# ScalarE program: issuing the per-pair attention loop and the hand-over to the gated FFN stage

A Trainium2 kernel in raw Bass, reviewed for correctness before it was run.

## The reference

~~~python
import numpy as np
import jax
import jax.numpy as jnp
def _softmax(x, axis=-1):
    return jax.nn.softmax(x, axis=axis)
def _gelu(x):
    return jax.nn.gelu(x, approximate=True)
def _silu(x):
    return jax.nn.silu(x)
def _sigmoid(x):
    return jax.nn.sigmoid(x)
def _layernorm(x, axis=-1, eps=1e-05):
    m = jnp.mean(x, axis=axis, keepdims=True)
    v = jnp.var(x, axis=axis, keepdims=True)
    return (x - m) / jnp.sqrt(v + eps)
def _scatter_add(tgt, idx, src, axis=0):
    return tgt.at[idx].add(src)
def _segment_sum(src, seg, n):
    return jax.ops.segment_sum(src, seg, n)
kernel_name = 'mk_seq_preln_d1_jaxref_r8_87dfdf'
def setup_inputs(seed: int=0):
    np.random.seed(seed)
    _w = jnp.asarray
    def _L0_attn_setup():
        import jax, jax.numpy as jnp
        import numpy as np
        B, N, D = (4, 256, 128)
        H, HD = (16, 64)
        MAX_SEQ = 512
        INNER = H * HD
        def _rope_tables(n, head_dim):
            inv_freq = 1.0 / 10000.0 ** (jnp.arange(0, head_dim, 2, dtype=jnp.float32) / head_dim)
            pos = jnp.arange(n, dtype=jnp.float32)
            ang = pos[:, None] * inv_freq[None, :]
            return (jnp.sin(ang), jnp.cos(ang))
        key = jax.random.key(seed)
        ks = jax.random.split(key, 5)
        s = 0.02
        return {'x': jax.random.normal(ks[0], (B, N, D), dtype=jnp.float32), 'ln_gamma': jnp.ones((D,), jnp.float32), 'ln_beta': jnp.zeros((D,), jnp.float32), 'w_qkv': jax.random.normal(ks[1], (D, 3 * INNER), dtype=jnp.float32) * s, 'w_out': jax.random.normal(ks[2], (INNER, D), dtype=jnp.float32) * s, 'b_out': jnp.zeros((D,), jnp.float32)}
    _L0_attn_in = _L0_attn_setup()
    def _L0_ffn_setup():
        import jax, jax.numpy as jnp
        import numpy as np
        BLOCK = 16
        _GRID = jnp.array([0.0, 0.5, 1.0, 1.5, 2.0, 3.0, 4.0, 6.0], dtype=jnp.float32)
        _MID = jnp.array([0.25, 0.75, 1.25, 1.75, 2.5, 3.5, 5.0], dtype=jnp.float32)
        def fp4_quant_dequant(x):
            shape = x.shape
            xb = x.reshape(shape[:-1] + (shape[-1] // BLOCK, BLOCK))
            scale = jnp.max(jnp.abs(xb), axis=-1, keepdims=True) / 6.0
            scale = jnp.maximum(scale, jnp.float32(1e-12))
            xn = xb / scale
            idx = jnp.searchsorted(_MID, jnp.abs(xn))
            q = _GRID[idx] * jnp.sign(xn) * scale
            return q.reshape(shape)
        def fp4_linear(x, w):
            xq = fp4_quant_dequant(x)
            wq = fp4_quant_dequant(w)
            return jnp.einsum('bsk,nk->bsn', xq, wq)
        key = jax.random.key(seed)
        k1, k2, k3, k4 = jax.random.split(key, 4)
        H, I = (128, 352)
        x = jax.random.normal(k1, (4, 512, H), dtype=jnp.float32)
        w_gate = jax.random.normal(k2, (I, H), dtype=jnp.float32) * 0.02
        w_up = jax.random.normal(k3, (I, H), dtype=jnp.float32) * 0.02
        w_down = jax.random.normal(k4, (H, I), dtype=jnp.float32) * 0.02
        return {'x': x, 'w_gate': w_gate, 'w_up': w_up, 'w_down': w_down}
    _L0_ffn_in = _L0_ffn_setup()
    _d = {'L0_attn_x': _L0_attn_in['x'], 'L0_attn_ln_gamma': _L0_attn_in['ln_gamma'], 'L0_attn_ln_beta': _L0_attn_in['ln_beta'], 'L0_attn_w_qkv': _L0_attn_in['w_qkv'], 'L0_attn_w_out': _L0_attn_in['w_out'], 'L0_attn_b_out': _L0_attn_in['b_out'], 'L0_ffn_w_gate': _L0_ffn_in['w_gate'], 'L0_ffn_w_up': _L0_ffn_in['w_up'], 'L0_ffn_w_down': _L0_ffn_in['w_down']}
    _x0 = _d['L0_attn_x']
    _d['L0_attn_x'] = jax.random.normal(jax.random.fold_in(jax.random.key(seed), 1), (4, 1024, 128), dtype=_x0.dtype)
    del _x0
    return _d
def reference(L0_attn_x, L0_attn_ln_gamma, L0_attn_ln_beta, L0_attn_w_qkv, L0_attn_w_out, L0_attn_b_out, L0_ffn_w_gate, L0_ffn_w_up, L0_ffn_w_down):
    def _L0_attn_ref(x, ln_gamma, ln_beta, w_qkv, w_out, b_out):
        import jax, jax.numpy as jnp
        import numpy as np
        B, N, D = (4, 256, 128)
        H, HD = (16, 64)
        MAX_SEQ = 512
        INNER = H * HD
        def _rope_tables(n, head_dim):
            inv_freq = 1.0 / 10000.0 ** (jnp.arange(0, head_dim, 2, dtype=jnp.float32) / head_dim)
            pos = jnp.arange(n, dtype=jnp.float32)
            ang = pos[:, None] * inv_freq[None, :]
            return (jnp.sin(ang), jnp.cos(ang))
        b, n, d = x.shape
        mu = jnp.mean(x, axis=-1, keepdims=True)
        var = jnp.var(x, axis=-1, keepdims=True)
        xn = (x - mu) / jnp.sqrt(var + 1e-05) * ln_gamma + ln_beta
        qkv = xn @ w_qkv
        q, k, v = jnp.split(qkv, 3, axis=-1)
        def to_heads(t):
            return t.reshape(b, n, H, HD).transpose(0, 2, 1, 3)
        q, k, v = (to_heads(q), to_heads(k), to_heads(v))
        sin, cos = _rope_tables(n, HD)
        sin = sin[None, None]
        cos = cos[None, None]
        half = HD // 2
        def rotate(t):
            t1, t2 = (t[..., :half], t[..., half:])
            return jnp.concatenate([t1 * cos - t2 * sin, t2 * cos + t1 * sin], axis=-1)
        qr, kr = (rotate(q), rotate(k))
        scale = HD ** (-0.5)
        scores = jnp.einsum('bhid,bhjd->bhij', qr, kr) * scale
        probs = jax.nn.softmax(scores, axis=-1)
        out = jnp.einsum('bhij,bhjd->bhid', probs, v)
        out = out.transpose(0, 2, 1, 3).reshape(b, n, INNER)
        return out @ w_out + b_out
    def _L0_ffn_ref(x, w_gate, w_up, w_down):
        import jax, jax.numpy as jnp
        import numpy as np
        BLOCK = 16
        _GRID = jnp.array([0.0, 0.5, 1.0, 1.5, 2.0, 3.0, 4.0, 6.0], dtype=jnp.float32)
        _MID = jnp.array([0.25, 0.75, 1.25, 1.75, 2.5, 3.5, 5.0], dtype=jnp.float32)
        def fp4_quant_dequant(x):
            shape = x.shape
            xb = x.reshape(shape[:-1] + (shape[-1] // BLOCK, BLOCK))
            scale = jnp.max(jnp.abs(xb), axis=-1, keepdims=True) / 6.0
            scale = jnp.maximum(scale, jnp.float32(1e-12))
            xn = xb / scale
            idx = jnp.searchsorted(_MID, jnp.abs(xn))
            q = _GRID[idx] * jnp.sign(xn) * scale
            return q.reshape(shape)
        def fp4_linear(x, w):
            xq = fp4_quant_dequant(x)
            wq = fp4_quant_dequant(w)
            return jnp.einsum('bsk,nk->bsn', xq, wq)
        gate = fp4_linear(x, w_gate)
        y = fp4_linear(x, w_up)
        h = jax.nn.silu(gate) * y
        return fp4_linear(h, w_down)
    x = L0_attn_x
    x = x + _L0_attn_ref(_layernorm(x, axis=-1), L0_attn_ln_gamma, L0_attn_ln_beta, L0_attn_w_qkv, L0_attn_w_out, L0_attn_b_out)
    x = x + _L0_ffn_ref(_layernorm(x, axis=-1), L0_ffn_w_gate, L0_ffn_w_up, L0_ffn_w_down)
    return x
_drawn_inputs = setup_inputs
def setup_inputs(seed=0):
    import zlib
    import numpy as np
    out = dict(_drawn_inputs(seed))
    spreads = {'L0_attn_ln_gamma': (1.0, 0.6),
     'L0_attn_ln_beta': (0.0, 0.473),
     'L0_attn_b_out': (0.0, 0.1)}
    factors = {'L0_attn_w_qkv': 3.289,
     'L0_attn_w_out': 3.333,
     'L0_ffn_w_gate': 5.669,
     'L0_ffn_w_up': 5.512,
     'L0_ffn_w_down': 5.537}
    for name, (base, spread) in spreads.items():
        noise = np.random.default_rng([zlib.crc32(name.encode()), seed]).standard_normal(out[name].shape)
        drawn = base * np.exp(spread * noise) if base else spread * noise
        out[name] = jnp.asarray(drawn.astype(out[name].dtype))
    for name, factor in factors.items():
        out[name] = (out[name] * factor).astype(out[name].dtype)
    return out
~~~

## The kernel before

This version deadlocked:

~~~text
DeadlockException: Deadlock detected!
simulate(): machine quiescent with 17 timeline(s) still parked — deadlock:
  core 0 I-1223: parked on SemWait { wait: SyncWait { sync_type: semaphore, id: 130, ant_name: Some("hi_done"), wait_mode: sem_ge_imm, wait_value: Some(1), wait_reg: None }, receive_overhead_ns: 35 }
  core 0 I-1225: parked on DeviceAcquire { device: Engine { engine: Pool, component: WAIT_STAGE }, role: OTHER, parts: DeviceParts { mask: 65535, mode: 0 } }
  core 0 I-1227: parked on DeviceAcquire { device: Engine { engine: Pool, component: WAIT_STAGE }, role: OTHER, parts: DeviceParts { mask: 65535, mode: 0 } }
  core 0 I-3112: parked on SemWait { wait: SyncWait { sync_type: semaphore, id: 159, ant_name: Some("gu_ps"), wait_mode: sem_ge_imm, wait_value: Some(3), wait_reg: None }, receive_overhead_ns: 8 }
  core 0 I-3114: parked on DeviceAcquire { device: Engine { engine: Activation, component: WAIT_STAGE }, role: OTHER, parts: DeviceParts { mask: 65535, mode: 0 } }
  core 0 I-3116: parked on DeviceAcquire { device: Engine { engine: Activation, component: WAIT_STAGE }, role: OTHER, parts: DeviceParts { mask: 65535, mode: 0 } }
  core 0 I-3118: parked on DeviceAcquire { device: Engine { engine: Activation, component: WAIT_STAGE }, role: OTHER, parts: DeviceParts { mask: 65535, mode: 0 } }
  core 0 I-3120: parked on DeviceAcquire { device: Engine { engine: Activation, component: WAIT_STAGE }, role: OTHER, parts: DeviceParts { mask: 65535, mode: 0 } }
[cut]
~~~

Parts that the change does not touch are left out, as marked.

~~~python
import itertools
from contextlib import ExitStack
import numpy as np
import concourse.bass as bass
from concourse import mybir
F32 = mybir.dt.float32
F32R = mybir.dt.float32r
I32 = mybir.dt.int32
ALU = mybir.AluOpType
ACT = mybir.ActivationFunctionType
AX = mybir.AxisListType
PART = 128
BATCH, TOKENS, D = 4, 1024, 128
HEADS, HD = 16, 64
INNER = HEADS * HD
FFN = 352
BLOCK = 16
EPS = 1e-5
SCALE = HD ** -0.5
TILES = BATCH * TOKENS // PART
TPB = TOKENS // PART
PPB = HEADS // 2
PAIRS = BATCH * PPB
JT = TOKENS // PART
CH = 512
RING = 8
STEPS = 2 * JT
HALF = TPB // 2
SETS = 3
FIRST_KEYS = 2
QUARTER = CH // 2
KSL = [(0, 128), (128, 128), (256, FFN - 256)]
GT = 4
GROUPS = TILES // GT
ROUND_C = 1.5 * 2.0 ** 22
TIES_DOWN = 1.0 - 2.0 ** -22
EXPONENT = 0x7F800000
RSQRT_SEED = 0x5F3759DF
# ... lines 39 to 43 left out
def block_program(nc, ctx, x_d, gamma_d, beta_d, wqkv_d, wout_d, bout_d, wg_d, wu_d, wd_d,
                  cos_d, sin_d, ident_d, sums_d, recips_d, out_d):
    def sb(name, shape, dt=F32):
        return ctx.enter_context(nc.sbuf_tensor(name, shape, dt))
    def sem(name):
        return ctx.enter_context(nc.semaphore(name))
# ... lines 50 to 95 left out
    W_COLS = 6 * D + FFN
# ... lines 97 to 104 left out
    st = [ctx.enter_context(nc.psum_tensor(f"st{i}", [PART, 2, CH], F32)) for i in range(2)]
    mx = ctx.enter_context(nc.psum_tensor("mx", [PART, 2, CH], F32))
    ms = ctx.enter_context(nc.psum_tensor("ms", [PART, CH], F32))
    po = ctx.enter_context(nc.psum_tensor("po", [PART, CH], F32))
# ... lines 109 to 124 left out
    maxcol_done = sem("maxcol_done")
    st_ps, exp_done, pv_ps, key_sum = sem("st_ps"), sem("exp_done"), sem("pv_ps"), sem("key_sum")
    recip_done, norm_done = sem("recip_done"), sem("norm_done")
    sums_out, sums_in, recips_out, recips_in = (sem(n) for n in ("sums_out", "sums_in", "recips_out", "recips_in"))
# ... lines 129 to 137 left out
    UNITS = (
# ... lines 139 to 145 left out
    FIRST, LAST_P = -2, PAIRS
    def batch_unit(P, d):
        if P % PPB == 5 and P < PAIRS - PPB and d in (3, 4):
            return [("X", P // PPB + 1, d - 3)]
        if P % PPB in (5, 6) and PPB < P < PAIRS and d == 7:
            return [("Y", 2 * (P // PPB - 1) + P % PPB - 5, 0)]
        return []
    def units_at(P, d):
        return [(kind, target(P, kind, u), u) for kind, u in UNITS[d]
                if 0 <= target(P, kind, u) < PAIRS] + batch_unit(P, d)
    order = [unit for P in range(FIRST, LAST_P + 1) for d in range(JT) for unit in units_at(P, d)]
    order += [("Y", GROUPS - 2, 0), ("Y", GROUPS - 1, 0)]
# ... lines 158 to 160 left out
    def read_out(engine, unit):
        engine.wait_ge(ms_free, order_of[unit] + 1)
    def keys_added(P, c):
        return (JT - FIRST_KEYS - 1) * (2 * P + c)
    ATTENTION_ROWS = slice(TPB, TILES)
    def batch_rows(b):
        return slice(b * TPB, (b + 1) * TPB)
    def over_pairs(pair, after={}):
        for P in range(FIRST, LAST_P + 1):
            pair(P)
            if P in after:
                after[P]()
# ... lines 173 to 177 left out
    def present(P):
        return 0 <= P < PAIRS
    block = ctx.enter_context(nc.Block())
    @block.sync
    def _(sp):
# ... lines 183 to 228 left out
        def pair(P):
            F, L = P - 1, P + 2
# ... lines 231 to 249 left out
        for b in range(1, BATCH):
            load_x(b)
        over_pairs(pair)
        for g in range(GROUPS):
            sp.wait_ge(y_done, g + 1)
# ... lines 255 to 258 left out
    def _(pool):
# ... lines 260 to 267 left out
        def add_step(P, i):
            c, jt = i // JT, i % JT
            if jt <= FIRST_KEYS:
                return
            wait(pool, exp_done, STEPS * P + i + 1)
            if jt == FIRST_KEYS + 1:
                if P > 0:
                    filled(pool, ("S", P - 1, c))
                first = probs[:, (STEPS * P + i - 1) % RING]
            else:
                pool.wait_ge(key_sum, keys_added(P, c) + jt - FIRST_KEYS - 1)
                first = psum_keys[:, c]
            nc.gpsimd.tensor_tensor(psum_keys[:, c], first, probs[:, (STEPS * P + i) % RING], ALU.add)\
              .then_inc(key_sum, 1)
        chain = [0]
        def link(ins):
# ... lines 284 to 357 left out
                variance(batch_rows(b), TILES + TPB * (b + 1), b + 3)
            if (P % PPB, i) == (3, 1):
                newton(ln_rstd[:, batch_rows(b)], batch_rows(b), b + 3)
                shift(batch_rows(b))
            if (P % PPB, i) == (3, 11):
                y_scales(2 * b)
                y_scales(2 * b + 1)
            if (P % PPB, i) == (4, 1):
                scale_y(2 * b)
            if (P % PPB, i) == (4, 5):
                scale_y(2 * b + 1)
            if (P % PPB, i) in ((5, 4), (6, 4)):
                round_y(2 * b + P % PPB - 5)
        def add_bias(b):
            pool.wait_ge(bout_in, 16)
            pool.wait_ge(xn_done, TPB * (b + 1))
            t = resid[:, b * TPB:(b + 1) * TPB, :]
            nc.gpsimd.tensor_tensor(t, t, bout[:, :].unsqueeze(1).broadcast_to([PART, TPB, D]), ALU.add)\
              .then_inc(bias_added, 1)
        def normalise(F, c):
            pool.wait_ge(recips_in, 32 * (2 * F + c) + 32)
            pool.wait_ge(po_copied, 2 * F + c + 1)
            t = oT[:, F % 2, bass.ts(c, CH)]
            nc.gpsimd.tensor_tensor(t, t, rsum[:, bass.ts(c, CH)], ALU.mult).then_inc(norm_done, 1)
        def rope_add(L, s):
            pool.wait_ge(cos_done, 4 * L + 2 * s + 2)
            pool.wait_ge(swap_in[s], 64 * L + 64)
            nc.gpsimd.tensor_tensor(raw[s], raw[s], swp[s], ALU.add).then_inc(rotated, 1)
        def rope_lo(L, s):
            pool.wait_ge(hi_done, 2 * L + s + 1)
            nc.gpsimd.tensor_tensor(heads[:, L % SETS, s, 1], raw[s], heads[:, L % SETS, s, 0].bitcast(F32), ALU.subtract)\
              .then_inc(lo_done, 1)
        def pair(P):
            F, N, L = P - 1, P + 1, P + 2
            b = (P + 1) // PPB
            for i in range(STEPS):
                if i == 0 and b < BATCH and P == max(PPB * b - 1, 0):
                    add_bias(b)
                if i == 1 and present(N):
                    rope_lo(N, 1)
                if present(P):
                    attention_norm(P, i)
                    ffn_norm(P, i)
                if i == 2 and present(F):
                    normalise(F, 0)
                if i == 7 and present(L):
                    rope_add(L, 0)
                if i == 9 and present(F):
                    normalise(F, 1)
                if i == 11 and present(L):
                    rope_add(L, 1)
                if i == 12 and present(L):
                    rope_lo(L, 0)
                if present(P):
                    add_step(P, i)
        round_weights()
        over_pairs(pair)
        def group(g, q):
            if g < GROUPS - 1:
                round_h(g, q)
        def last_roots():
            variance(batch_rows(BATCH - 1), 2 * TILES, BATCH + 2)
            newton(ln_rstd[:, batch_rows(BATCH - 1)], batch_rows(BATCH - 1), BATCH + 2)
            shift(batch_rows(BATCH - 1))
        def last_scales():
            for g in (GROUPS - 2, GROUPS - 1):
                y_scales(g)
        def last_scaled():
            for g in (GROUPS - 2, GROUPS - 1):
                scale_y(g)
            round_y(GROUPS - 2)
        over_groups(group, {0: last_roots, 1: last_scales, 2: last_scaled, 3: lambda: round_y(GROUPS - 1)})
    @block.scalar
    def _(act):
        act.wait_ge(ln_in, 48)
        for c in range(2):
            act.wait_ge(xnT_ps, c + 1)
            nc.scalar.activation(xnT[:, bass.ts(c, CH)], halves[c], ACT.Identity, bias=beta[:, 0:1],
                                 scale=gamma[:, 0:1]).then_inc(xnT_done, 1)
        def ffn_weights():
            for m, wT in enumerate((wgT, wuT)):
                act.wait_ge(wT_ps, m + 1)
                nc.scalar.activation(wT[:, :], st[1][:, m, 0:FFN], ACT.Copy).then_inc(wT_done, 1)
            act.wait_ge(wT_ps, 3)
            nc.scalar.activation(wdT[:, 0:2, :].rearrange("p c d -> p (c d)"), halves[0][:, 0:2 * D], ACT.Copy)\
              .then_inc(wT_done, 1)
            kn = KSL[2][1]
            nc.scalar.activation(wdT[0:kn, 2, :], halves[0][0:kn, 2 * D:3 * D], ACT.Copy).then_inc(wT_done, 1)
        def normalise_x(b, c):
            act.wait_ge(rstd_done, 1)
            if b > 1:
                filled(act, ("X", b - 1, 1))
            else:
                act.wait_ge(xnT_ps, 2)
            for t in range(HALF * c, HALF * c + HALF):
                j = b * TPB + t
                nc.scalar.activation(xn[:, t, :], resid[:, j, :], ACT.Identity, bias=ln_shift[:, j:j + 1],
                                     scale=ln_rstd[:, j:j + 1]).then_inc(xn_done, 1)
        def normalise_y(g):
            b = g // 2
            act.wait_ge(rstd_done, b + 2)
            filled(act, ("V", PPB * b + PPB - 1, 1))
            for t in range(GT):
                j = g * GT + t
                nc.scalar.activation(y_val[g][:, t * D:(t + 1) * D], resid[:, j, :], ACT.Identity,
                                     bias=ln_shift[:, j:j + 1], scale=ln_rstd[:, j:j + 1]).then_inc(y_normalised, 1)
        def x_evac(b, c):
            filled(act, ("X", b, c))
            nc.scalar.activation(xnT[:, b * TOKENS + c * CH:b * TOKENS + (c + 1) * CH], ms[:, :], ACT.Identity,
                                 bias=beta[:, 0:1], scale=gamma[:, 0:1]).then_inc(ms_free, 1)
        def y_evac(g):
            filled(act, ("Y", g, 0))
            nc.scalar.activation(yT[:, g * CH:(g + 1) * CH], ms[:, :], ACT.Copy).then_inc(ms_free, 1)
        def exp(P, i):
            step_n = STEPS * P + i
            act.wait_ge(st_ps, step_n + 1)
            if step_n >= RING:
                act.wait_ge(pv_ps, step_n - RING + 1)
                old, c, jt = (step_n - RING) // STEPS, ((step_n - RING) // JT) % 2, (step_n - RING) % JT
                if jt < FIRST_KEYS:
                    act.wait_ge(key_part, 2 * (2 * old + c) + 2)
                else:
                    act.wait_ge(key_sum, keys_added(old, c) + max(jt - FIRST_KEYS, 1))
            nc.scalar.activation(probs[:, step_n % RING], st[step_n % 2][:, :], ACT.Exp, scale=SCALE)\
              .then_inc(exp_done, 1)
        def v_evac(N, u):
            filled(act, ("V", N, u))
            wait(act, pv_ps, STEPS * (N - 1))
            nc.scalar.activation(v[:, N % 2, HALF * u:HALF * u + HALF].rearrange("p t d -> p (t d)"), ms[:, :], ACT.Copy)\
              .then_inc(ms_free, 1)
        def sum_copy(F, c):
            filled(act, ("S", F, c))
            wait(act, sums_out, 16 * (2 * F + c - 1))
            nc.scalar.activation(sums[:, c, :], ms[:, 0:QUARTER], ACT.Copy).then_inc(ms_free, 1)
        def po_copy(F, c):
            act.wait_ge(pv_ps, STEPS * F + JT * c + JT)
            if F > 1:
                filled(act, ("O", F - 2, c))
            nc.scalar.activation(oT[:, F % 2, bass.ts(c, CH)], po[:, :], ACT.Copy).then_inc(po_copied, 1)
        def hi(L, s):
            act.wait_ge(rotated, 2 * L + s + 1)
            wait(act, st_ps, STEPS * (L - SETS + 1))
            nc.scalar.activation(heads[:, L % SETS, s, 0], raw[s], ACT.Copy).then_inc(hi_done, 1)
        def pair(P):
            F, L = P - 1, P + 2
            for d in range(JT):
                if present(P):
                    exp(P, 2 * d)
                    exp(P, 2 * d + 1)
                if d == 5 and present(L):
                    hi(L, 0)
                if d == 6 and L == 0:
                    ffn_weights()
                if d == 7 and present(L):
                    hi(L, 1)
                for kind, X, u in units_at(P, d):
                    if kind == "V":
                        v_evac(X, u)
                if (P, d) == (LAST_P, 0):
                    act.wait_ge(pv_ps, STEPS * PAIRS - JT + FIRST_KEYS)
                    act.wait_ge(key_part, 4 * PAIRS)
                    gate_tanh(0, (0,))
                if d == 0 and present(F):
                    po_copy(F, 1)
                if d == 4 and present(P):
                    po_copy(P, 0)
                for kind, X, u in units_at(P, d):
                    if kind == "S":
                        sum_copy(X, u)
                    if kind == "X":
                        x_evac(X, u)
                    if kind == "Y":
                        y_evac(X)
                if P % PPB == 5 and P < PAIRS - PPB and d in (0, 2):
                    normalise_x(P // PPB + 1, d // 2)
                if P % PPB == 3 and PPB < P < PAIRS and d in (1, 2):
                    normalise_y(2 * (P // PPB - 1) + d - 1)
        def gate_tanh(g, tiles):
            for t in tiles:
                n = GT * g + t
                wait(act, gu_ps, n + 1)
                nc.scalar.activation(tanh_all[:, t * FFN:(t + 1) * FFN], gate_up[n % 2][:, 0, 0:FFN], ACT.Tanh,
                                     scale=0.5).then_inc(tanh_done, 1)
        def copy_hT(g):
            kn = KSL[2][1]
            for t in range(GT):
                wait(act, hT_ps, GT * g + t + 1)
                at = t * 3 * PART
                nc.scalar.activation(hT[:, at:at + 2 * PART], hT_banks[t % 2][:, 0:2 * PART], ACT.Copy)
                nc.scalar.activation(hT[0:kn, at + 2 * PART:at + 3 * PART], hT_banks[t % 2][0:kn, 2 * PART:3 * PART],
                                     ACT.Copy).then_inc(hT_done, 1)
        def group(g, q):
            gate_tanh(g, (2, 3))
            if g == 2:
                normalise_y(GROUPS - 2)
                normalise_y(GROUPS - 1)
            if g < GROUPS - 1:
                gate_tanh(g + 1, (0, 1))
            if g > 1:
                copy_hT(g - 2)
        over_groups(group, {4: lambda: y_evac(GROUPS - 2), 5: lambda: y_evac(GROUPS - 1)})
        copy_hT(GROUPS - 2)
        copy_hT(GROUPS - 1)
    @block.vector
    def _(dve):
        chain = [0]
        def link(ins):
            ins.then_inc(step, 1)
            chain[0] += 1
            dve.wait_ge(step, chain[0])
        def rsqrt(y, t, a):
            link(nc.vector.tensor_scalar(y.bitcast(I32), t.bitcast(I32), 1, None, ALU.logical_shift_right))
            link(nc.vector.tensor_scalar(y.bitcast(I32), y.bitcast(I32), -1.0, float(RSQRT_SEED),
                                         ALU.mult, ALU.add))
            for _ in range(3):
                link(nc.vector.scalar_tensor_tensor(a, y, -0.5, y, ALU.mult, ALU.mult))
                link(nc.vector.tensor_tensor(a, a, t, ALU.mult))
                link(nc.vector.scalar_tensor_tensor(y, a, 1.5, y, ALU.add, ALU.mult))
        def half_statistics(b, half):
            for t in range(b * TPB + HALF * half, b * TPB + HALF * half + HALF):
                nc.vector.bn_stats(ln_stats[:, t, :], resid[:, t, :]).then_inc(stats_done, 1)
        def tile_statistics(b):
            for half in range(2):
                half_statistics(b, half)
        def columns(b):
            return (m[:, b * TPB:(b + 1) * TPB] for m in (ln_mean, ln_var, ln_tmp0, ln_tmp1, ln_tmp2, ln_rstd))
        def variance(b):
            mean, var, tmp0, tmp1, tmp2, rstd = columns(b)
            me, se, mo, so = (ln_stats[:, b * TPB:(b + 1) * TPB, i] for i in (1, 2, 4, 5))
            link(nc.vector.tensor_tensor(mean, me, mo, ALU.add))
            link(nc.vector.tensor_scalar(mean, mean, 0.5, None, ALU.mult))
            link(nc.vector.tensor_tensor(tmp0, me, mo, ALU.subtract))
            link(nc.vector.scalar_tensor_tensor(tmp0, tmp0, 0.25, tmp0, ALU.mult, ALU.mult))
            link(nc.vector.tensor_tensor(var, se, so, ALU.add))
            link(nc.vector.scalar_tensor_tensor(var, var, 1.0 / D, tmp0, ALU.mult, ALU.add))
            link(nc.vector.tensor_scalar(tmp0, var, EPS, None, ALU.add))
        def first_root(b):
            mean, var, tmp0, tmp1, tmp2, rstd = columns(b)
            rsqrt(rstd, tmp0, tmp1)
        def second_root(b):
            mean, var, tmp0, tmp1, tmp2, rstd = columns(b)
            link(nc.vector.tensor_tensor(tmp1, rstd, rstd, ALU.mult))
            link(nc.vector.tensor_tensor(tmp0, tmp1, var, ALU.mult))
            link(nc.vector.tensor_scalar(tmp0, tmp0, EPS, None, ALU.add))
            rsqrt(tmp2, tmp0, tmp1)
            link(nc.vector.tensor_tensor(rstd, rstd, tmp2, ALU.mult))
        def blocked(y):
            return y.rearrange("p (b k) -> p b k", k=BLOCK)
        def block_scales(x, scale, blocks, maxima, reciprocals):
            am, sc, rs = (b[:, 0:blocks] for b in (maxima, scale, reciprocals))
            link(nc.vector.tensor_reduce(am, blocked(x), AX.X, ALU.max, apply_absolute_value=True))
            link(nc.vector.tensor_scalar(sc, am, 1.0 / 6.0, 1e-12, ALU.mult, ALU.max))
            link(nc.vector.reciprocal(rs, sc))
            link(nc.vector.tensor_scalar(rs, rs, TIES_DOWN, None, ALU.mult))
        def scaled(x, val, blocks, reciprocals):
            return nc.vector.tensor_tensor(blocked(val), blocked(x), each(reciprocals, blocks), ALU.mult)
        def exponents(val, exp):
            return nc.vector.tensor_scalar(exp.bitcast(I32), val.bitcast(I32), EXPONENT, None, ALU.bitwise_and)
        def round_and_scale(val, exp, scale, blocks):
            link(nc.vector.tensor_tensor(val, val, exp, ALU.add))
            link(nc.vector.tensor_tensor(val, val, exp, ALU.subtract))
            return nc.vector.tensor_tensor(blocked(val), blocked(val), each(scale, blocks),
                                           ALU.mult)
        def rounding_constants(exp):
            return nc.vector.tensor_scalar(exp, exp, 1.0, ROUND_C, ALU.max, ALU.mult)
        def normalise_first():
            for t in range(TPB):
                nc.vector.tensor_scalar(xn[:, t, :], resid[:, t, :], ln_mean[:, t:t + 1], ln_rstd[:, t:t + 1],
                                        ALU.subtract, ALU.mult).then_inc(xn_done, 1)
        dve.wait_ge(x_in[0], 16)
        tile_statistics(0)
        dve.wait_ge(stats_done, TPB)
        variance(0)
        first_root(0)
        second_root(0)
        normalise_first()
        dve.wait_ge(ln_in, 48)
        nc.vector.tensor_tensor(mask[:, :], ident[:, 0:HALF], ident[:, HD:HD + HALF], ALU.add).then_inc(mask_done, 1)
        dve.wait_ge(mask_done, 1)
        def quantise_weights():
            dve.wait_ge(ffw_in, 16 * 7)
            block_scales(w_raw[:, 0:W_COLS], qscale, W_COLS // BLOCK, amax, qrecip)
            link(scaled(w_raw[:, 0:W_COLS], w_quant[:, 0:W_COLS], W_COLS // BLOCK, qrecip))
            link(exponents(w_quant[:, 0:W_COLS], w_work[:, 0:W_COLS]))
            rounding_constants(w_work[:, 0:W_COLS]).then_inc(w_val_done, 1)
        def row_maxima(N, u):
            t, half = u // 2, u % 2
            dve.wait_ge(mx_full, 16 * N + u + 1)
            banks = (mx, st[0], st[1])[u % 3] if N == 0 and u < 12 else mx
            nc.vector.tensor_reduce(negmax[:, t // HALF, :, t % HALF, half], banks[:, :], AX.X, ALU.max, negate=True)\
              .then_inc(mx_free, 1)
        def max_columns(N, c):
            dve.wait_ge(mx_free, 16 * N + 8 * c + 8)
            nc.vector.tensor_reduce(maxcol[:, c].rearrange("p (a k) -> p a k", a=2)[:, :, 0:HALF], negmax[:, c], AX.X,
                                    ALU.min).then_inc(maxcol_done, 1)
        def spread_maxima(N, c):
            filled(dve, ("B", N, c))
            if N > 0:
                dve.wait_ge(st_ps, STEPS * (N - 1) + JT * (c + 1))
            tiles = [PART, HALF, PART]
            nc.vector.tensor_tensor(max_rows[:, bass.ts(c, CH)].rearrange("p (t q) -> p t q", t=HALF),
                                    ms[:, 0:PART].unsqueeze(1).broadcast_to(tiles),
                                    mask[:, :].unsqueeze(2).broadcast_to(tiles), ALU.mult).then_inc(ms_free, 1)
        def first_keys(P, c, a):
            dve.wait_ge(exp_done, STEPS * P + JT * c + FIRST_KEYS)
            if P > 0 and a == 0:
                filled(dve, ("S", P - 1, c))
            nc.vector.tensor_reduce(first_sum[:, c, a], probs[:, 0:FIRST_KEYS, a].rearrange("p r n -> p n r"), AX.X,
                                    ALU.add).then_inc(key_part, 1)
        def rope_parts(L, u):
            s, part = u // 2, bass.ts(u % 2, CH)
            if L == 0 and u == 0:
                dve.wait_ge(tables_in, 32)
            filled(dve, ("K", L, u))
            wait(dve, lo_done, 2 * (L - 1) + s + 1)
            wait(dve, swap_in[s], 64 * L)
            nc.vector.tensor_tensor(raw[s][:, part], ms[:, :], cos[:, part], ALU.mult).then_inc(cos_done, 1)
            nc.vector.tensor_tensor(sin_part[:, s, part], ms[:, :], sin[:, part], ALU.mult).then_inc(ms_free, 1)
        def reciprocals(F, c):
            dve.wait_ge(sums_in, 16 * (2 * F + c) + 16)
            nc.vector.reciprocal(spread[:, c, :], spread[:, c, :]).then_inc(recip_done, 1)
        def accumulate(F, u):
            filled(dve, ("O", F, u))
            if F > 0:
                read_out(dve, ("O", F - 1, u))
            if F % PPB == 0:
                dve.wait_ge(bias_added, F // PPB + 1)
            first = (F // PPB) * TPB + HALF * u
            t = resid[:, first:first + HALF, :].rearrange("p t d -> p (t d)")
            nc.vector.tensor_tensor(t, ms[:, :], t, ALU.add).then_inc(ms_free, 1)
        def pair(P):
            F = P - 1
            for d in range(JT):
                for second in range(2):
                    N, u = maxima_at(P, d, second)
                    if present(N):
                        row_maxima(N, u)
                        if u in (7, 15):
                            max_columns(N, u // 8)
                for kind, X, u in units_at(P, d):
                    if kind == "K":
                        rope_parts(X, u)
                    if kind == "B":
                        spread_maxima(X, u)
                    if kind == "O" and present(P):
                        accumulate(X, u)
                if present(P) and d in (1, 3, 5, 6):
                    first_keys(P, d // HALF, int(d in (3, 6)))
                if d == 3 and present(F) and present(P):
                    reciprocals(F, 1)
                if d == 7 and present(P):
                    reciprocals(P, 0)
                if present(P):
                    next_batch(P, d)
                    finished_batch(P, d)
        def next_batch(P, d):
            if P < 2 and d in (1, 4, 7):
                n = 2 + 3 * P + d // 3
                dve.wait_ge(x_in[n // 2], 16)
                half_statistics(n // 2, n % 2)
            if P in (2, 3) and d == 4:
                seed_shift((ln_rstd, ln_tmp2)[P - 2], ATTENTION_ROWS, P - 1)
            if P in (2, 3) and d == 7:
                seed((ln_rstd, ln_tmp2)[P - 2], ATTENTION_ROWS)
        def finished_batch(P, d):
            b = P // PPB - 1
            if b < 0:
                return
            if (P % PPB, d) in ((1, 4), (1, 7)):
                read_out(dve, ("O", PPB * b + PPB - 1, 1))
                half_statistics(b, d // 7)
            if (P % PPB, d) == (2, 4):
                seed_shift(ln_rstd, batch_rows(b), b + 3)
            if (P % PPB, d) == (2, 7):
                seed(ln_rstd, batch_rows(b))
            for g in (2 * b, 2 * b + 1):
                if (P % PPB, d) == (3, 4):
                    maxima_y(g)
                if (P % PPB, d) == (3, 7):
                    reciprocals_y(g)
                if (P % PPB, d) == (4 + g % 2, 4):
                    exponents_y(g)
                if (P % PPB, d) == (4 + g % 2, 7):
                    constants_y(g)
        def seed_shift(y, rows, root):
            dve.wait_ge(roots_begun, root)
            y, t = y[:, rows].bitcast(I32), ln_tmp0[:, rows].bitcast(I32)
            link(nc.vector.tensor_scalar(y, t, 1, None, ALU.logical_shift_right))
        def seed(y, rows):
            y = y[:, rows].bitcast(I32)
            nc.vector.tensor_scalar(y, y, -1.0, float(RSQRT_SEED), ALU.mult, ALU.add).then_inc(seeds_done, 1)
        def maxima_y(g):
            dve.wait_ge(y_normalised, GT * (g + 1))
            if g >= 2:
                dve.wait_ge(y_scale_done, g - 1)
            nc.vector.tensor_reduce(y_amax[:, g % 2], blocked(y_val[g]), AX.X, ALU.max, apply_absolute_value=True)\
              .then_inc(y_max_done, 1)
        def reciprocals_y(g):
            dve.wait_ge(y_scale_done, g + 1)
            if g >= 2:
                dve.wait_ge(y_scaled, g - 1)
# ... lines 759 to 766 left out
        quantise_weights()
        over_pairs(pair)
        dve.wait_ge(pv_ps, STEPS * PAIRS - JT + FIRST_KEYS)
        dve.wait_ge(key_part, 4 * PAIRS)
        def gated(g, q):
            wait(dve, hT_ps, GT * (g - 2))
            for t in range(GT):
# ... lines 774 to 777 left out
                if g == 0 and t == 1:
                    dve.wait_ge(key_sum, keys_added(PAIRS, 0))
                    dve.wait_ge(pv_ps, STEPS * PAIRS)
                wait(dve, tanh_done, GT * g + t + 1)
                link(nc.vector.scalar_tensor_tensor(h, e, 1.0, gate[:, 0:FFN], ALU.add, ALU.mult))
                nc.vector.scalar_tensor_tensor(h, h, 0.5, up[:, 0:FFN], ALU.mult, ALU.mult).then_inc(h_done, 1)
            if g < 2:
                accumulate(PAIRS - 1, g)
                read_out(dve, ("O", PAIRS - 1, g))
                half_statistics(BATCH - 1, g)
            if g == 0:
                reciprocals(PAIRS - 1, 1)
                filled(dve, ("S", PAIRS - 1, 1))
            if g in (2, 3):
                for last in (GROUPS - 2, GROUPS - 1):
# ... lines 793 to 825 left out
    def _(pe):
# ... lines 827 to 849 left out
        def scores(P, i):
            c, jt, step_n = i // JT, i % JT, STEPS * P + i
            if i == 0:
                pe.wait_ge(lo_done, 2 * P + 2)
# ... lines 854 to 867 left out
        def times_v(step_n):
            P, i = step_n // STEPS, step_n % STEPS
            c, jt = i // JT, i % JT
            pe.wait_ge(exp_done, step_n + 1)
# ... lines 872 to 875 left out
            for a in range(2):
                last = mm(po[HD * a:HD * a + HD, :], v[:, P % 2, jt, HD * a:HD * a + HD],
                          probs[:, step_n % RING, a], start=(jt == 0), stop=(jt == JT - 1))
            last.then_inc(pv_ps, 1)
        def batch(X):
            return xnT[:, (X // PPB) * TOKENS:(X // PPB + 1) * TOKENS]
# ... lines 882 to 919 left out
        def softmax_sums(F, c):
            bank(("S", F, c))
            pe.wait_ge(key_part, 2 * (2 * F + c) + 2)
            pe.wait_ge(key_sum, keys_added(F, c + 1))
            for part in (first_sum, psum_keys):
                for j in range(4):
# ... lines 926 to 929 left out
        def output_projection(F, u):
# ... lines 931 to 936 left out
            last.then_inc(ms_full, 1)
        def pair(P):
            for d in range(JT):
                N, u = maxima_at(P, d, 0)
# ... lines 941 to 955 left out
                if (P, d) == (LAST_P, 0):
                    pe.wait_ge(mx_free, 16 * PAIRS)
                    gate_and_up(0, (0,))
                for n in (STEPS * P + 2 * d - 2, STEPS * P + 2 * d - 1):
                    if 0 <= n < STEPS * PAIRS:
                        times_v(n)
                for kind, X, u in units_at(P, d):
# ... lines 963 to 1020 left out
        def group(g, q):
            gate_and_up(g, (2, 3))
            if g < 2:
                output_projection(PAIRS - 1, g)
            if g == 1:
                read_out(pe, ("O", PAIRS - 1, 1))
            if g < GROUPS - 1:
                gate_and_up(g + 1, (0, 1))
            if g > 1:
                down(g - 2)
        over_pairs(pair, {-2: ffn_weights})
        pe.wait_ge(exp_done, STEPS * PAIRS)
        pe.wait_ge(po_copied, 2 * PAIRS)
        gate_and_up(0, (1,))
        over_groups(group, {4: lambda: last_y(GROUPS - 2), 5: lambda: last_y(GROUPS - 1)})
        down(GROUPS - 2)
        down(GROUPS - 1)
_INS = ['L0_attn_x', 'L0_attn_ln_gamma', 'L0_attn_ln_beta', 'L0_attn_w_qkv', 'L0_attn_w_out',
# ... lines 1039 to 1044 left out
def kernel(**inputs):
# ... lines 1046 to 1051 left out
    for name in _INS:
        a = _np.ascontiguousarray(inputs[name])
        arrays[f"in_{name}_dram"] = a
        args.append(nc.dram_tensor(f"in_{name}_dram", a.shape, _mybir.dt.from_np(a.dtype), kind="ExternalInput").ap())
    cos, sin = rope_tables()
    for name, a in (("cos", cos), ("sin", sin), ("ident", _np.eye(PART, dtype=_np.float32))):
        arrays[f"in_{name}_dram"] = _np.ascontiguousarray(a)
        args.append(nc.dram_tensor(f"in_{name}_dram", a.shape, _mybir.dt.float32, kind="ExternalInput").ap())
    for name in ("sums", "recips"):
        args.append(nc.dram_tensor(name, (2, TOKENS), _mybir.dt.float32, kind="Internal").ap())
    out = nc.dram_tensor("out_0_dram", (TILES, PART, D), _mybir.dt.float32, kind="ExternalOutput").ap()
# ... lines 1063 to 1067 left out
~~~

## The change

The ScalarE block defined its work for every head pair but went straight to the FFN groups, while the other engines walk `over_pairs(pair)` first. The change issues that pair loop on ScalarE. It then waits until the last softmax-weighted products and key sums are done, takes the tanh of gate tile 1, and enters `over_groups`. ScalarE thus follows the same order as TensorE, VectorE and GpSimd.

~~~diff
--- before.py
+++ after.py
@@ -554,8 +554,12 @@
             if g < GROUPS - 1:
                 gate_tanh(g + 1, (0, 1))
             if g > 1:
                 copy_hT(g - 2)
+        over_pairs(pair)
+        act.wait_ge(key_sum, keys_added(PAIRS, 0))
+        act.wait_ge(pv_ps, STEPS * PAIRS)
+        gate_tanh(0, (1,))
         over_groups(group, {4: lambda: y_evac(GROUPS - 2), 5: lambda: y_evac(GROUPS - 1)})
         copy_hT(GROUPS - 2)
         copy_hT(GROUPS - 1)
     @block.vector
~~~

## The check

The check is the build for the chip, then a run in the instruction-level simulator with its race detector on. The run must end, and the outputs must be finite and agree with the reference within bounds. The ways it can end:

A. it passes
B. a data race: two accesses to the same memory (SBUF, PSUM or DRAM) that nothing orders, a PSUM bank conflict among them
C. a semaphore race: a wait that different increments can meet, or an increment or clear that is not ordered with a wait and can change what the wait sees
D. deadlock or hang: instructions wait on each other for ever, whether the build finds the cycle, the simulator stops, or the run times out
E. NaN or inf turns up in an output or on the way
F. wrong values: finite, but they differ from the reference by more than the check allows
G. a read of memory that was never written or still holds another tile's data, or an access out of bounds
H. the build refuses the kernel: no space, an operand or instruction that the hardware rules do not allow, or a check of the builder such as low-precision accumulation
I. the chip stops the program with an error

## The review, before the run

**Reported deadlock.** GpSimd sat on `hi_done >= 1`, which only `hi(L, s)` in ScalarE's `pair` increments. ScalarE sat on `gu_ps >= 3`, the first wait of `group(0)`. Both follow from `pair` never being called. The new `over_pairs(pair)` stands after the defs of `gate_tanh`, `copy_hT` and `group`, so every closure name is bound when it runs.

**Exp ring.** Each slot is reused after 8 steps. `exp` waits for `pv_ps >= step_n - 7`. For jt 0 and 1 it also waits for `key_part`, and for later jt for `key_sum`. GpSimd makes 5 adds per half (jt 3 to 7), and `max(jt - FIRST_KEYS, 1)` gives 1, 1, 2, 3, 4, 5 for jt 2 to 7. This matches the first add reading slots 2 and 3 together. VectorE's `first_keys` for half 0 ends at d = 3, and ScalarE needs it at d = 4. There is no cycle.

**Rope chain at the start.** In P = -2, `rope_add(0,0)` precedes `hi(0,0)`, which precedes `rope_lo(0,0)`. `rope_lo(N,1)` is deferred to i = 1 of the next pair, after `hi(L,1)` at d = 7. ScalarE's `ffn_weights()` at d = 6 waits for `wT_ps`, which TensorE raises after its own `pair(-2)`. The visible work of that pair needs nothing that ScalarE issues later.

**Early tile 0, at (LAST_P, 0).**
- TensorE waits for `mx_free >= 512`, which is 16 maxima times 32 pairs, then issues `gate_and_up(0, (0,))`.
- ScalarE waits for `pv_ps >= 506` and `key_part >= 128`. Steps 504 and 505 are the last products reading ring slots 0 and 1, and 128 covers every `first_keys` call. If `tanh_all` begins in those slots, the overwrite is ordered.
- GpSimd's adds read only slots 2 to 7.

**New waits.** `keys_added(PAIRS, 0)` is 5 × 64 = 320, exactly GpSimd's total, and its last add is in P = 31. `STEPS * PAIRS` is 512; TensorE reaches it with `times_v(510)` and `times_v(511)` at d = 0 of the last pair, before its own `po_copied` wait. `po_copy(31, 1)` already needed 512. Both waits can be met, and neither depends on later ScalarE work.

**Tile 1 and after.** TensorE issues `gate_and_up(0, (1,))` after `exp_done >= 512` and `po_copied >= 64`. ScalarE supplies both inside `over_pairs(pair)`. `gate_tanh(0, (1,))` waits for `gu_ps >= 2`, and `group(0)` goes on with tiles 2 and 3. Each tile therefore gets one tanh, in VectorE's order for `tanh_done >= GT * g + t + 1`. VectorE takes the same `key_sum` and `pv_ps` waits at g = 0, t = 1.

**Tail.** `normalise(31, 1)` on GpSimd needs `reciprocals(31, 1)`, which VectorE issues after the four tiles and `accumulate(31, 0)` of group 0. That projection needs `normalise(31, 0)`, whose reciprocal was issued at P = 31, d = 7. `round_h(0)` comes only after GpSimd's pair loop, and VectorE's group 0 does not visibly need it. No cycle appears.

**Side counts.** `normalise_x` runs at P = 5, 13 and 21 for batches 1 to 3, before `add_bias` at P = 7, 15 and 23 asks for 16, 24 and 32. `Y` units 0 to 5 are evacuated in the pair loop, and 6 and 7 by the `over_groups` callbacks, so none is taken twice.

**PSUM.** ScalarE reads `gate_up` after `gu_ps`, and VectorE after `tanh_done`. The guard on TensorE's rewrite is in omitted lines. The added lines bring in no new bank.

**Numerics.** The change adds no new formula; it issues existing instructions. FP4 rounding at ties remains a small general risk.

**Least trusted place.** This is the aliasing of `tanh_all` and `h` onto `probs`, with the early tile 0. The declarations are omitted, so the partial wait rests on tile 0 of both lying in slots 0 and 1. The matching VectorE wait at t = 1 supports that reading.

Chances: A 0.79, B 0.06, C 0.02, D 0.06, E 0.01, F 0.03, G 0.01, H 0.01, I 0.01.

Forecast: A.

## The result

The version passed the check.

## Why

**The failed run decides the main point.** The diff adds four lines and changes nothing else, so the version before is this program without them.
- In code order, GpSimd reaches `pool.wait_ge(hi_done, 2 * L + s + 1)` in `rope_lo(0, 0)` at P = -2. It asks for 1, which is the reported wait.
- The increment stands in ScalarE's `hi(L, 0)`, in a `pair` that was defined and never issued.
- ScalarE itself stood at `wait(act, gu_ps, n + 1)` with n = 2 in `gate_tanh(0, (2, 3))`, which asks for 3. TensorE issues tiles 2 and 3 of that group only after its own pair loop.

`over_pairs(pair)` on ScalarE supplies the missing increments, and the run ends.

**Place of the loop.** At (LAST_P, 0), TensorE raises `gu_ps` for tile 0 and ScalarE takes its tanh inside `pair`. TensorE then waits `pe.wait_ge(exp_done, STEPS * PAIRS)` (512) and `pe.wait_ge(po_copied, 2 * PAIRS)` (64) before `gate_and_up(0, (1,))`. ScalarE makes 16 × 32 exps and two `po_copy` calls per pair in the loop, so both totals are met.
- With `gate_tanh(0, (1,))` before the loop, ScalarE would wait for `gu_ps >= 2`. TensorE would wait for exps that stand later on ScalarE, a deadlock (not run).
- With the loop above `def gate_tanh`, the call at LAST_P would find the name unbound, and the program would fail while being built (not run).

**Counts of the new waits.** GpSimd adds at jt 3 to 7, five per half, over 64 halves. That makes 320, equal to `keys_added(PAIRS, 0)`. `times_v` makes 512 increments of `pv_ps`, the last two at (LAST_P, 0) on TensorE. A value one higher in either wait could never be met (not run).

**One tanh per tile.** Tile 0 comes in `pair` and tile 1 from the new line. `gate_tanh(g, (2, 3))` gives 16 over eight groups, and `gate_tanh(g + 1, (0, 1))` gives 14. The total is 32, which VectorE's last `wait(dve, tanh_done, GT * g + t + 1)` needs at g = 7, t = 3. Without the tile 1 line, tile 2's increment would meet the wait meant for tile 1. VectorE would then read a tanh that was never made and later hang (not run).

**The exp ring.** `exp` waits for `pv_ps` of the step eight back. It then waits for `key_part` at jt 0 and 1, or `key_sum` from jt 2. The values 1, 1, 2, 3, 4, 5 fit GpSimd's first add, which reads slots 2 and 3 together. The version before never issued these ScalarE lines, so of the two runs shown only the passing one exercises them.

**The early tile.** `act.wait_ge(pv_ps, STEPS * PAIRS - JT + FIRST_KEYS)` asks for 506. This covers steps 504 and 505, the last products to read slots 0 and 1. `key_part >= 128` covers four `first_keys` calls in each of 32 pairs.

**Not settled.** No run drops the two new waits one at a time. On ScalarE, `po_copy(31, 1)` already waited for `pv_ps >= 512`, so that new wait is redundant by program order. Its visible exps ask `key_sum` for at most 315, so 320 is new there. It may already be implied by the last `S` unit, whose place in `UNITS` is not printed. The layout that would make the `key_sum` wait necessary is not printed either.

## On a chip

No chip run is shown. The Trainium skill's page "ScalarE: Activation LUTs" gives `exp` a measured error of up to 165 ULP from its spline tables, and in this code the attention result later passes through FP4 rounding, where a small difference near a tie can pick another grid value. How much of the check's bound that would use on a chip is left open.

## The review in hindsight

The forecast was right. The deciding step was tying both ends of the deadlock report to one cause: "Both follow from `pair` never being called." It then showed that the new waits can be met, with "exactly GpSimd's total" for 320 and `times_v(510)` and `times_v(511)` for 512. It also checked that TensorE's `exp_done` and `po_copied` waits are fed inside the restored loop, which closes the most likely new cycle.

One count fell short. "Each tile therefore gets one tanh" was argued around group 0 and not added up over all eight groups. The visible lines give 1 + 1 + 16 + 14 = 32 against VectorE's last wait of 32, so the claim holds.

The review was right to place least trust in the presumed sharing of memory between `tanh_all`, `h` and `probs`, whose declarations are not printed. It said that the matching VectorE wait supports its reading of the layout, which is as far as the printed lines go.

## What to carry to other kernels

When hand-synchronised engines each walk the same schedule, check that every engine issues its loop as well as defining it: one uncalled body left 17 timelines parked. After restoring such a loop, total each semaphore's increments against its largest wait. Then confirm that the call stands before any wait whose increment depends on it through another engine. At a hand-over between stages, count each tile's work once across the end of the old loop, the added lines and the new loop.
